# A change to a kernel

A Trainium2 kernel in Tile. Each change is traced through the code before it is run; then its result is given, and at the end why.

## The inputs

From the reference program:

~~~python
kernel_name = 'mk_conv_attn_hybrid_d4_conv_nhwc256_0fd46f'
~~~

The reference program's inputs, by name, type and shape:

~~~text
x: float32 [4, 32, 32, 256]
L0_conv_ln1_g: float32 [256]
L0_conv_ln1_b: float32 [256]
L0_conv_w_in: float32 [256, 512]
L0_conv_b_in: float32 [512]
L0_conv_conv_w: float32 [3, 3, 1, 512]
L0_conv_conv_b: float32 [512]
L0_conv_w_x: float32 [512, 144]
L0_conv_w_dt: float32 [16, 512]
L0_conv_dt_bias: float32 [512]
L0_conv_A_log: float32 [512, 64]
L0_conv_D_skip: float32 [512]
L0_conv_ln2_g: float32 [512]
L0_conv_ln2_b: float32 [512]
L0_conv_w_out: float32 [512, 256]
L0_conv_b_out: float32 [256]
L1_conv_w1: float32 [1, 1, 256, 128]
L1_conv_b1: float32 [128]
L1_conv_g1: float32 [128]
L1_conv_be1: float32 [128]
L1_conv_m1: float32 [128]
L1_conv_v1: float32 [128]
L1_conv_w2: float32 [3, 3, 4, 128]
L1_conv_b2: float32 [128]
L1_conv_g2: float32 [128]
L1_conv_be2: float32 [128]
L1_conv_m2: float32 [128]
L1_conv_v2: float32 [128]
L1_conv_w3: float32 [1, 1, 128, 256]
L1_conv_b3: float32 [256]
L2_attn_edge_index: int32 [2, 69632]
L2_attn_Wq: float32 [256, 256]
L2_attn_bq: float32 [256]
L2_attn_Wk: float32 [256, 256]
L2_attn_bk: float32 [256]
L2_attn_Wv: float32 [256, 256]
L2_attn_bv: float32 [256]
L2_attn_Wo: float32 [256, 256]
L2_attn_bo: float32 [256]
L2_attn_gamma: float32 [256]
L2_attn_beta: float32 [256]
L2_ffn_router_w: float32 [8, 256]
L2_ffn_w1: float32 [8, 256, 256]
L2_ffn_b1: float32 [8, 256]
L2_ffn_w2: float32 [8, 256, 256]
L2_ffn_b2: float32 [8, 256]
L3_attn_W_in: float32 [256, 1024]
L3_attn_b_in: float32 [1024]
L3_attn_W_conv: float32 [512, 512]
L3_attn_b_conv: float32 [512]
L3_attn_A_log: float32 [512, 16]
L3_attn_W_bc: float32 [512, 32]
L3_attn_b_bc: float32 [32]
L3_attn_W_dt: float32 [512, 512]
L3_attn_b_dt: float32 [512]
L3_attn_W_out: float32 [512, 256]
L3_attn_b_out: float32 [256]
L3_ffn_gate_w: float32 [256, 8]
L3_ffn_gate_b: float32 [8]
L3_ffn_W1: float32 [8, 256, 512]
L3_ffn_b1: float32 [8, 512]
L3_ffn_W2: float32 [8, 512, 256]
L3_ffn_b2: float32 [8, 256]
~~~

## The kernel

This version passes the check below. Parts that the changes do not touch are left out, as marked.

~~~python
from contextlib import ExitStack
from itertools import chain
# ... lines 3 to 9 stand in the diff
AF = mybir.ActivationFunctionType
ALU = mybir.AluOpType
AX = mybir.AxisListType
PSUM = bass.MemoryType.PSUM
DRAM = bass.MemoryType.DRAM
P = 128
NB = 4
L = 1024
TB = L // P
C = 256
DI = 512
DC = DI // P
# ... lines 22 to 27 stand in the diff
    ("front", 0, None), ("front", 1, None), ("front", 2, None), ("front", 3, None), ("middle", 0, (0, 0)),
    ("middle", 1, (0, 1)), ("middle", 2, (0, 2)), ("middle", 3, (0, 3)), ("last", 0, (3, 0)),
    ("last", 1, (3, 1)), ("last", 2, (3, 2)), ("last", 3, (3, 3)),
)
EARLY = 1
SAFE = 40.0
SCATTERED = 1
AHEAD = 12
LATEST = 5
DRAIN = 4
BETWEEN = 8
LEAD, LAG, TICKS = 0.0, 4.0, 2
VEC_PACKS = (
# ... lines 41 to 51 left out
    (("L2_ffn_b1", 16), ("L3_ffn_b1", 32)),
# ... lines 53 to 68 left out
def by_columns(per, fixed, of=0):
# ... lines 70 to 73 left out
class Metered:
    COST = {
# ... lines 76 to 83 left out
        "scalar": {"activation": by_columns(0.95, 0.18), "copy": by_columns(0.95, 0.18)},
        "gpsimd": {
            "tensor_tensor": by_columns(2.3, 0.06), "memset": by_columns(1.0, 0.1),
            "indirect_dma_start": lambda **_: 1.0,
# ... lines 88 to 91 left out
    def __getattr__(self, key):
        got = getattr(self.what, key)
        if self.name is None:
            return Metered(got, self.clock, key) if key in self.COST else got
        cost = self.COST[self.name].get(key)
        if cost is None:
            return got
        def run(*args, **kw):
            self.clock[self.name] += cost(*args, **kw)
            return got(*args, **kw)
        return run
class Wait(tuple):
    pass
END = object()
class Hybrid:
    def __init__(self, ctx, tc, a, out):
# ... lines 108 to 110 left out
        self.const = const = ctx.enter_context(tc.tile_pool(name="const", bufs=1))
        self.dram = ctx.enter_context(tc.tile_pool(name="dram", bufs=1, space=DRAM))
        self.ident = const.tile([P, P], F32, name="ident")
# ... lines 114 to 116 left out
        order = const.tile([P, NEXP], I32, name="order")
        nc.gpsimd.iota(order, pattern=[[-1, NEXP]], base=NEXP, channel_multiplier=0)
        self.order = const.tile([P, NEXP], F32, name="orderf")
# ... lines 120 to 124 left out
        self.x0 = const.tile([P, TB, C], F32, name="x0")
        nc.sync.dma_start(self.x0, self.image(a["x"].rearrange("b h w c -> (b h w) c"), 0))
        self.w_in0 = self.weight(const, "L0_conv_w_in", 2)
        self.vec = {}
        first = self.load_vectors(const, 0)
        for _ in self.norm(const, self.x0, TB, self.x0, "ln0"):
            pass
        with tc.tile_pool(name="vpsum", bufs=1, space=PSUM) as pp:
# ... lines 133 to 139 left out
    def keep(self, key, shape, dtype=F32):
        self.mem[key] = self.dram.tile(
            shape, dtype, name="_".join(str(k) for k in key)
        )
        return self.mem[key]
    def side_psum(self, pool):
        self.psum, self.turn = pool, 0
    def ps(self, name, shape=(P, 512), dtype=F32):
        self.turn += 1
        tag, bufs = (("s", 2), ("s", 2), ("acc", 1))[self.turn % 3]
        return self.psum.tile(list(shape), dtype, tag=tag, name=name, bufs=bufs)
    def pipe(self, items, *steps, cost=1.0, cut=False):
        items = list(items)
        for tick in range(len(items) + len(steps) - 1):
            for s in reversed(range(len(steps))):
                if 0 <= tick - s < len(items):
                    steps[s](items[tick - s])
                    if cut and s:
                        yield cost
            yield cost if tick < len(items) else 0.5
    def load_vectors(self, sp, n):
        nc, a, pack = self.nc, self.a, VEC_PACKS[n]
        rows = sum(k for _, k in pack)
# ... lines 163 to 175 left out
    def turn_vectors(self, n, stage, ps):
        rows = stage.shape[0]
# ... lines 178 to 184 left out
    def rows(self, name):
# ... lines 186 to 209 left out
    def norm(self, pool, src, n, out, tag):
        nc = self.nc
        mv = pool.tile([P, n, 2], F32, tag=tag + "_mv", name=tag + "_mv")
        def stats(j):
            st = pool.tile([P, 6], F32, tag=tag + "_st", name=tag + "_st", bufs=2)
            nc.vector.bn_stats(st, src[:, j, :])
            nc.vector.bn_aggr(mv[:, j, :], st)
        yield from self.pipe(range(n), stats, cost=0.8)
# ... lines 218 to 228 left out
    def turned(self, src, n, dst, gain=None):
        nc = self.nc
        def one(item):
            c, g = item
            ps = self.ps("ps_tr")
            for k in range(4):
                nc.tensor.transpose(
                    ps[:, k * P : (k + 1) * P], src[:, 4 * g + k, c * P : (c + 1) * P], self.ident
                )
            to = dst[:, c, g * 512 : (g + 1) * 512]
            if gain is None:
                nc.scalar.copy(to, ps)
            else:
                nc.scalar.activation(
                    to, ps, AF.Identity, bias=gain[1][:, c : c + 1], scale=gain[0][:, c : c + 1]
                )
        yield from self.pipe([(c, g) for c in range(2) for g in range(n // 4)], one, cost=0.8)
# ... lines 246 to 252 left out
    def mm(self, ps, w, src, chunks, cols):
        for k in range(chunks):
            self.nc.tensor.matmul(
                ps, lhsT=w(k), rhs=src[:, k, cols], start=(k == 0), stop=(k == chunks - 1)
            )
    def scan_setup(self, stage, name, n):
        nc, pool = self.nc, self.const
        G = P // n
# ... lines 261 to 269 left out
        for k, raw in raws.items():
            m = raw.shape[0]
            turned = stage.tile([m, P], F32, name=f"At{k}_" + name)
# ... lines 273 to 280 left out
        for s in range(3):
            rows = slice(32 * s, 32 * s + 32)
# ... lines 283 to 287 left out
        mine = stage.tile([P, G], F32, name="mine_" + name)
# ... lines 289 to 299 left out
    def scans(self, mp, psum):
        nc = self.nc
        units = []
        for scan in SCANS:
            G = P // self.states[scan[0]]
# ... lines 305 to 311 left out
        chunks, rows, waiting = {}, {}, []
# ... lines 313 to 317 left out
        def load_rows(scan):
            bct, n = self.mem["bc", *scan], self.states[scan[0]]
            both = mp.tile([P, 2, L], F32, tag="rows", name="rows", bufs=2)
# ... lines 321 to 363 left out
        def chunks_ahead(k, late=False):
            if not late and unit(k + AHEAD) and units[k + AHEAD][2:] == (0, 0, 0):
                waiting.append(k + AHEAD)
            while waiting:
# ... lines 368 to 374 left out
                chunk(waiting.pop(0))
# ... lines 376 to 385 left out
        def load(k):
            scan, d, c, i, j = units[k]
            n = self.states[scan[0]]
            G = P // n
# ... lines 390 to 395 left out
        def decay(k):
            scan, d, c, i, j = units[k]
            G = P // self.states[scan[0]]
# ... lines 399 to 402 left out
        def first(k):
# ... lines 404 to 407 left out
            G = P // self.states[scan[0]]
# ... lines 409 to 416 left out
        def pair(k):
# ... lines 418 to 425 left out
            for g in range(2):
                for j in range(2):
                    at = 32 * (2 * g + j)
# ... lines 429 to 483 left out
    def advance(self):
# ... lines 485 to 496 left out
        cost = next(self.stage, None)
# ... lines 498 to 500 left out
        if isinstance(cost, Wait):
            self.wait = tuple(cost)
        return cost
    def run(self):
# ... lines 505 to 508 left out
        with tc.tile_pool(name="scan", bufs=1) as mp, tc.tile_pool(
            name="scps", bufs=1, space=PSUM
        ) as psum, tc.tile_pool(name="sdps", bufs=1, space=PSUM) as side, tc.manual_schedule():
# ... lines 512 to 529 left out
    def steps(self, fp, key, w, src, chunks, bias, u, between=None):
# ... lines 531 to 534 left out
        got = {}
# ... lines 536 to 554 left out
        def add(item, by=nc.gpsimd):
            d, g = item
            r, e, one, l = got[item]
            nc.vector.scalar_tensor_tensor(e, one, -1.0, e, ALU.add, ALU.subtract)
            by.tensor_tensor(l, l, e, ALU.subtract)
            by.tensor_tensor(r, l, r, ALU.add)
            by.tensor_tensor(l, r, u[:, d, g * 512 : (g + 1) * 512], ALU.mult)
        def split(item):
# ... lines 563 to 565 left out
            X = fp.tile([P, 3, 512], BF16, tag="parts", name="parts", bufs=3)
            rest = tile2("x", 2)
# ... lines 568 to 571 left out
        def low(item, by=nc.gpsimd):
            rest, X = got[item]
            by.tensor_tensor(X[:, 2, :], rest, X[:, 1, :], ALU.subtract)
        def store(item):
            d, g = item
            _, X = got.pop(item)
# ... lines 578 to 582 left out
        items = [(d, g) for d in range(DC) for g in range(2)]
        if between is not None:
            ahead, items = items[:2], items[2:]
# ... lines 586 to 603 left out
        yield from self.pipe(items, project, add, split, low, store, cost=3.0)
    def prepare0(self, st):
        nc, vec = self.nc, self.vec
# ... lines 607 to 609 left out
        ps = self.ps("ps_b", (P, C))
# ... lines 611 to 625 left out
        ps = self.ps("ps_m", (P, C))
# ... lines 627 to 634 left out
    def front(self, b):
        nc, tc, vec = self.nc, self.tc, self.vec
        R, N = 16, 64
        key = (0, b)
        with tc.tile_pool(name=f"f{b}", bufs=1, side="right") as op:
# ... lines 640 to 643 left out
            with tc.tile_pool(name=f"fa{b}", bufs=1, side="right") as fp:
# ... lines 645 to 647 left out
                    x = fp.tile([P, TB, C], F32, name="x0")
# ... lines 649 to 699 left out
                            diag = fp.tile([P, 9, P], F32, tag="diag", name="diag", bufs=2)
# ... lines 701 to 737 left out
            with tc.tile_pool(name=f"fb{b}", bufs=1, side="right") as fp:
# ... lines 739 to 764 left out
    def image(self, flat, b):
        return flat[b * L : (b + 1) * L, :].rearrange("(j p) c -> p j c", p=P)
# ... lines 767 to 770 left out
    def back0(self, b, tb):
        nc, tc, vec = self.nc, self.tc, self.vec
        with tc.tile_pool(name=f"k{b}", bufs=1, side="right") as sp:
# ... lines 774 to 777 left out
            def fetch(d):
                nc.sync.dma_start(u[:, d, :], self.mem["u", 0, b, d])
                yield from self.scanned((0, b), [y[:, k, :] for k in range(DC)], d)
# ... lines 781 to 807 left out
            def stats(j):
                st = sp.tile([P, 6], F32, tag="b0st", name="b0st", bufs=2)
# ... lines 810 to 821 left out
            def add(j):
                nc.vector.scalar_tensor_tensor(
                    tb[:, j, :], got.pop(j)[:, :C], r[:, j : j + 1], tb[:, j, :], ALU.mult, ALU.add
                )
            yield from self.pipe(range(TB), project, add, cost=1.7)
    def prepare1(self, st):
        nc, vec = self.nc, self.vec
        G, CG = 32, 4
# ... lines 830 to 835 left out
        w2 = st.tile([P, 9, P], F32, name="w2")
# ... lines 837 to 864 left out
    def layer1(self, b, tb):
        nc, tc = self.nc, self.tc
        with tc.tile_pool(name=f"l1{b}", bufs=1, side="right") as fp:
            w1 = self.weight(fp, "L1_conv_w1", 2, self.a["L1_conv_w1"].rearrange("i j c m -> (i j c) m"))
            w3 = fp.tile([P, C], F32, name="w3")
            nc.sync.dma_start(w3, self.a["L1_conv_w3"].rearrange("i j c m -> (i j c) m"))
            w2 = fp.tile([P, 9, P], F32, name="w2_")
# ... lines 872 to 888 left out
            def conv(item):
# ... lines 890 to 902 left out
                if k == 8:
                    nc.scalar.activation(
                        h2[:, g * 512 : (g + 1) * 512], ps, AF.Relu,
                        bias=self.shift1[1], scale=self.scale1[1],
# ... lines 907 to 915 left out
            def add(j):
                tj = tb[:, 2 * j : 2 * j + 2, :]
                nc.vector.tensor_tensor(tj, got.pop(j), tj, ALU.add)
                nc.scalar.activation(tj, tj, AF.Relu)
            yield from self.pipe(range(TB // 2), up, add, cost=1.0)
    def mask_prepare(self):
# ... lines 922 to 924 left out
        full, rest = divmod(ne, P)
        self.mask = self.ctx.enter_context(
            tc.tile_pool(name="maskd", bufs=1, space=DRAM)
# ... lines 928 to 932 left out
        with tc.tile_pool(name="mprep", bufs=1) as mp:
            neg = mp.tile([P, 2048], F32, name="neg")
            nc.gpsimd.memset(neg, NEG)
            ends = mp.tile([P, 2, ne], F32, name="ends")
# ... lines 937 to 980 left out
            order = mp.tile([P, ne], F32, name="sorted")
            few = SCATTERS[0][1]
# ... lines 983 to 1011 left out
    def scatter(self):
        nc, tc = self.nc, self.tc
        ne = self.where.shape[1]
        def zeros(j):
            nc.gpsimd.indirect_dma_start(
                out=self.mask,
                out_offset=bass.IndirectOffsetOnAxis(ap=self.where[:, j : j + 1], axis=0),
                in_=self.zero,
                in_offset=None,
                bounds_check=L * L - 1,
                oob_is_err=False,
            )
        for i, (first, end) in enumerate(SCATTERS):
# ... lines 1025 to 1042 left out
    def prepare2(self, st):
        nc, vec = self.nc, self.vec
# ... lines 1045 to 1047 left out
        ps = self.ps("ps_bo", (P, C))
# ... lines 1049 to 1063 left out
        self.onesb = self.const.tile([P, P], BF16, name="onesb")
# ... lines 1065 to 1067 left out
    def attention(self, b, tb):
        nc, tc, vec = self.nc, self.tc, self.vec
        with tc.tile_pool(name=f"at{b}", bufs=1, side="right") as op:
# ... lines 1071 to 1079 left out
            with tc.tile_pool(name=f"aa{b}", bufs=1, side="right") as fp:
# ... lines 1081 to 1084 left out
                def project(item):
                    w, dst, bias, sc, c, g = item
# ... lines 1087 to 1092 left out
                yield from self.pipe(
# ... lines 1094 to 1100 left out
                    project, cost=1.7,
# ... lines 1102 to 1121 left out
            with tc.tile_pool(name=f"ab{b}", bufs=1, side="right") as fp:
                yield from self.shift(fp, qT, kT, mT, maskT, go, f"large{b}")
            with tc.tile_pool(name=f"ac{b}", bufs=1, side="right") as fp:
# ... lines 1125 to 1160 left out
    def finished(self, b, fp, tb, nh, att, xa, wo, tag=None):
# ... lines 1162 to 1184 left out
        ps = self.ps("ps_n3", (P, 2, 64))
# ... lines 1186 to 1196 left out
        with tc.If(go, preferred_fallthrough_block=True, label=label):
# ... lines 1198 to 1201 left out
    def row_max(self, fp, qT, kT, mT, mask):
# ... lines 1203 to 1206 left out
        got = {}
        yield 1.0
        def scores(item):
# ... lines 1210 to 1212 left out
            for i in range(2):
                rows = slice(64 * (hp % 2) + 32 * i, 64 * (hp % 2) + 32 * i + 32)
# ... lines 1215 to 1225 left out
        def largest(item):
            nb, hp, g = item
            two = got.pop(item)
# ... lines 1229 to 1231 left out
        yield from self.pipe(
            [(nb, hp, g) for nb in range(TB) for hp in range(4) for g in range(2)],
            scores, largest, cost=1.4,
        )
        m = fp.tile([P, TB, HEADS], F32, name="mneg")
        nc.vector.tensor_reduce(m, mx, AX.X, ALU.max, negate=True)
# ... lines 1238 to 1252 left out
        yield from self.pipe([(c, g) for c in range(2) for g in range(2)], turn, cost=0.8)
    def heads(self, fp, halves, qT, kT, v, maskT, mT):
        nc = self.nc
        got, acc = {}, {}
        def scores(step):
            nh, hp, kb = step
            qs = slice(nh * 512, (nh + 1) * 512)
            c, at = hp // 2, 64 * (hp % 2)
            alone = self.alone
            if alone:
                both = self.scan_psum.tile([P, 2, 512], F32, tag="x", name="ps_sx", bufs=2)
                two = [both[:, i, :] for i in range(2)]
            else:
                two = [self.psum.tile([P, 512], F32, tag="s", name="ps_sc", bufs=2) for _ in range(2)]
            rows = [slice(at + 32 * i, at + 32 * i + 32) for i in range(2)]
            for i in range(2):
                nc.tensor.matmul(
                    two[i], lhsT=kT[rows[i], c, kb * P : (kb + 1) * P], rhs=qT[rows[i], c, qs],
                    start=True, stop=False,
                )
            for i in range(2):
                nc.tensor.matmul(
                    two[i], lhsT=self.onesb[rows[i], :], rhs=mT[rows[i], c, qs],
# ... lines 1276 to 1278 left out
            for i in range(2):
                nc.tensor.matmul(
                    two[i], lhsT=self.identb, rhs=maskT[:, kb, qs], start=False, stop=True
                )
            if alone:
                nc.scalar.activation(p, both, AF.Exp)
                return
            for i in range(2):
                nc.scalar.activation(p[:, i, :], two[i], AF.Exp)
        def values(step):
            nh, hp, kb = step
            c, at = hp // 2, 64 * (hp % 2)
            if kb == 0:
                acc[0] = self.psum.tile([P, 512], F32, tag="acc", name="ps_at", bufs=1)
            p = got.pop(step)
# ... lines 1294 to 1301 left out
            if kb == TB - 1:
                raw, sums = halves[nh]
                nc.scalar.copy(raw[at : at + 64, c, :], acc[0][:64, :])
                nc.scalar.copy(sums[at : at + 64, c, :], acc[0][64:, :])
        return scores, values
    def projected(self, fp, nh, att, xa, wo, tag):
        nc = self.nc
        y = fp.tile([P, 4, C], F32, tag="y", name="y_at")
        got = {}
        def project(j):
            got[j] = ps = (
                self.psum.tile([P, 2, C], F32, tag=tag, name="ps_wo", bufs=2) if tag
                else self.ps("ps_wo", (P, 2, C))
# ... lines 1315 to 1322 left out
        def add(j):
            m = nh * 4 + 2 * j
            nc.vector.tensor_tensor(y[:, 2 * j : 2 * j + 2, :], got.pop(j), xa[:, m : m + 2, :], ALU.add)
        yield from self.pipe(range(2), project, add, cost=1.7)
        return y
    def normed(self, fp, tb, nh, y):
        nc = self.nc
        yield from self.norm(fp, y, 4, y, "lny")
        for j in range(0, 4, 2):
            yj, tj = y[:, j : j + 2, :], tb[:, nh * 4 + j : nh * 4 + j + 2, :]
            nc.gpsimd.tensor_tensor(yj, yj, self.gamma.unsqueeze(1).to_broadcast([P, 2, C]), ALU.mult)
# ... lines 1334 to 1336 left out
    def prepare_moe(self, st):
        nc, a = self.nc, self.a
        self.router, self.b2, raws = {}, {}, {}
        for which, router, b2 in (
            (2, "L2_ffn_router_w", "L2_ffn_b2"), (3, "L3_ffn_gate_w", "L3_ffn_b2")
        ):
            wr = self.const.tile([P, 2, NEXP], F32, name=f"wr{which}")
            if a[router].shape[0] == NEXP:
                raws[which] = st.tile([NEXP, C], F32, name=f"raw{which}")
                nc.sync.dma_start(raws[which], a[router])
            else:
                nc.sync.dma_start(wr, a[router].rearrange("(k p) e -> p k e", p=P))
            self.router[which] = wr
            self.b2[which] = self.const.tile([NEXP, C], F32, name=f"b2{which}")
            nc.sync.dma_start(self.b2[which], a[b2])
        self.gb = self.const.tile([P, NEXP], F32, name="gb")
        nc.sync.dma_start(
# ... lines 1354 to 1360 stand in the diff
                nc.tensor.transpose(
                    ps[:, k * NEXP : (k + 1) * NEXP], raw[:, k * P : (k + 1) * P],
                    self.ident[:NEXP, :NEXP],
                )
            nc.vector.tensor_copy(
                self.router[which].rearrange("p k e -> p (k e)"), ps[:, : 2 * NEXP]
            )
    def moe(self, which, b, tb, side="right", pause=False):
        nc, tc, a = self.nc, self.tc, self.a
        w1, w2, b1, hidden = (
            (a["L2_ffn_w1"], a["L2_ffn_w2"], self.vec["L2_ffn_b1"], 256) if which == 2
# ... lines 1372 to 1377 stand in the diff
            xT = (
                self.x0.rearrange("p (k j) c -> p k (j c)", k=2) if side == "left"
                else xp.tile([P, 2, L], F32, name="xTm")
# ... lines 1381 to 1390 stand in the diff
                we2 = op.tile([P, KH, C], F32, tag="we2", name="we2", bufs=2)
                nc.sync.dma_start(we2, w2[e].rearrange("(k p) n -> p k n", p=P))
                return we1, we2
            if not pause:
                begin()
            with tc.tile_pool(name=f"mg{which}{b}", bufs=1, side=side) as gp:
                xn = gp.tile([P, TB, C], F32, name="xnm")
                yield from self.norm(gp, tb, TB, xn, "lnm")
                self.passed.add(("normed", b))
                yield from self.turned(xn, TB, xT)
                lg = gp.tile([P, TB, NEXP], F32, name="lg")
                ps = self.ps("ps_lg", (P, TB, NEXP))
                for j in range(TB):
                    for k in range(2):
                        nc.tensor.matmul(
                            ps[:, j, :], lhsT=xT[:, k, j * P : (j + 1) * P],
                            rhs=self.router[which][:, k, :], start=(k == 0), stop=(k == 1),
                        )
                self.passed.add(("logits", b))
                yield 3.0
                if which == 2:
                    nc.vector.tensor_copy(lg, ps)
                else:
                    nc.vector.tensor_tensor(
                        lg, ps, self.gb.unsqueeze(1).to_broadcast([P, TB, NEXP]), ALU.add
                    )
                yield 0.5
                if which == 2:
                    for j in range(0, TB, 2):
# ... lines 1420 to 1427 stand in the diff
                    for k in range(4):
                        nc.tensor.transpose(
                            ps[:NEXP, k * P : (k + 1) * P], cw[:, 4 * g + k, :], self.ident
                        )
                    nc.scalar.copy(cT[:, g * 512 : (g + 1) * 512], ps[:NEXP, :])
                yield from self.pipe(range(2), turn, cost=0.8)
                got = {}
                def last(j):
                    got[j] = ps = self.ps("ps_b2", (P, 2, C))
                    for i in range(2):
                        m = 2 * j + i
                        nc.tensor.matmul(
                            ps[:, i, :], lhsT=cT[:, m * P : (m + 1) * P], rhs=self.b2[which],
                            start=True, stop=True,
                        )
                def add(j):
                    tj = tb[:, 2 * j : 2 * j + 2, :]
                    nc.vector.tensor_tensor(tj, got.pop(j), tj, ALU.add)
                yield from self.pipe(range(TB // 2), last, add, cost=1.0)
            if pause:
# ... lines 1448 to 1453 stand in the diff
                kind, e, g, i = item
                we1, we2 = weights[e]
                if kind == "h":
                    if i == 0:
                        hidden_of[e, g] = op.tile([P, KH, 512], F32, tag="h", name="h_m", bufs=2)
                        if g == 1 and e + 1 < NEXP:
                            weights[e + 1] = expert_weights(e + 1)
                    got[item] = ps = self.ps("ps_h")
                    self.mm(
                        ps, lambda k: we1[:, k, i * P : (i + 1) * P], xT, 2,
                        slice(g * 512, (g + 1) * 512),
                    )
                    return
                h = hidden_of[e, g]
                got[item] = ps = self.ps("ps_e", (P, 2, C))
                if beside:
                    got[item] = ps, op.tile([P, 2, C], F32, tag="ym", name="y_m", bufs=2)
                for s in range(2):
                    m = 2 * i + s
                    for f in range(KH):
                        nc.tensor.matmul(
                            ps[:, s, :], lhsT=h[:, f, m * P : (m + 1) * P], rhs=we2[:, f, :],
                            start=(f == 0), stop=(f == KH - 1),
                        )
            def two(item):
                kind, e, g, i = item
                if kind == "h":
                    nc.scalar.activation(
                        hidden_of[e, g][:, i, :], got.pop(item), AF.Gelu,
                        bias=b1[:, e * KH + i : e * KH + i + 1],
                    )
                    return
                if beside:
                    ps, y = got[item]
                    for s in range(2):
                        m = 4 * g + 2 * i + s
                        nc.scalar.activation(y[:, s, :], ps[:, s, :], AF.Copy, scale=cw[:, m, e : e + 1])
                    return
                ps = got.pop(item)
                for s in range(2):
                    m = 4 * g + 2 * i + s
                    nc.vector.scalar_tensor_tensor(
                        tb[:, m, :], ps[:, s, :], cw[:, m, e : e + 1], tb[:, m, :],
                        ALU.mult, ALU.add,
                    )
            def three(item):
                kind, e, g, i = item
                if kind == "h":
                    return
                m = 4 * g + 2 * i
                tj = tb[:, m : m + 2, :]
                nc.gpsimd.tensor_tensor(tj, tj, got.pop(item)[1], ALU.add)
            items = []
            blocks = [(e, g) for e in range(NEXP) for g in range(2)]
            for n in range(len(blocks) + 1):
                if n < len(blocks):
                    items += [("h", *blocks[n], i) for i in range(KH)]
                if n:
# ... lines 1512 to 1518 stand in the diff
            return gp.tile(full, F32, tag=tag, name=tag)
        def tile2(tag):
            return gp.tile([P, TB], F32, tag=tag, name=tag)
        def wide(x):
            return x.unsqueeze(2).to_broadcast(full)
        mx = tile2("r_mx")
        nc.vector.tensor_reduce(mx, lg, AX.X, ALU.max)
        nc.vector.tensor_tensor(lg, lg, wide(mx), ALU.subtract)
        nc.scalar.activation(lg, lg, AF.Exp)
        yield 0.5
        sm = tile2("r_sm")
        nc.vector.tensor_reduce(sm, lg, AX.X, ALU.add)
        nc.vector.reciprocal(sm, sm)
        nc.vector.tensor_tensor(lg, lg, wide(sm), ALU.mult)
        yield 0.5
# ... lines 1534 to 1540 stand in the diff
            )
            nc.vector.tensor_reduce(top, hot, AX.X, ALU.max)
            nc.vector.tensor_tensor(hot, hot, wide(top), ALU.is_equal)
            return hot
        one = best(lg, "r_one")
        yield 0.8
        rest = tile3("r_rest")
# ... lines 1548 to 1555 stand in the diff
            nc.vector.reciprocal(sm, sm)
            nc.vector.tensor_tensor(cw, cw, wide(sm), ALU.mult)
        yield 0.5
    def front3(self, b, tb):
        nc, tc, vec = self.nc, self.tc, self.vec
        N = 16
        key = (3, b)
        with tc.tile_pool(name=f"g{b}", bufs=1, side="right") as op:
            u = op.tile([P, DC, L], F32, name="u3")
            w_dt = self.weight(op, "L3_attn_W_dt", DC)
            w_bc = self.weight(op, "L3_attn_W_bc", DC)
            bbc = op.tile([2 * N, 1], F32, name="bbc")
            nc.sync.dma_start(bbc, self.a["L3_attn_b_bc"].rearrange("(p o) -> p o", o=1))
            with tc.tile_pool(name=f"ga{b}", bufs=1, side="right") as fp:
                xm = fp.tile([P, DC, L], F32, name="xm")
                w_cv = self.weight(fp, "L3_attn_W_conv", DC)
                with tc.tile_pool(name=f"gb{b}", bufs=1, side="right") as ip:
                    w_in = self.weight(ip, "L3_attn_W_in", 2)
                    xn = ip.tile([P, TB, C], F32, name="xn3")
                    xT = ip.tile([P, 2, L], F32, name="xT3")
                    yield from self.norm(ip, tb, TB, xn, "ln3")
                    yield from self.turned(xn, TB, xT)
                    nc.sync.dma_start(self.keep(("t", b), [P, TB, C]), tb)
                    def main(item):
                        d, g = item
                        cols = slice(g * 512, (g + 1) * 512)
                        ps = self.ps("ps_p3")
                        self.mm(ps, lambda k: w_in[:, k, d * P : (d + 1) * P], xT, 2, cols)
                        nc.scalar.activation(
                            xm[:, d, cols], ps, AF.Identity, bias=vec["L3_attn_b_in"][:, d : d + 1]
                        )
                    halves = [(d, g) for d in range(DC) for g in range(2)]
                    yield from self.pipe(halves, main, cost=1.7)
                    got = {}
                    def gate(item):
                        got[item] = ps = self.ps("ps_g3")
                        d, g = item
                        self.mm(
                            ps, lambda k: w_in[:, k, DI + d * P : DI + (d + 1) * P], xT, 2,
                            slice(g * 512, (g + 1) * 512),
                        )
                    def silu(item):
# ... lines 1598 to 1601 left out
                        for g in range(2):
                            nc.scalar.activation(
                                x[:, g * 512 : (g + 1) * 512], got.pop((d, g)), AF.Silu,
                                bias=vec["L3_attn_b_in"][:, DC + d : DC + d + 1],
                            )
                        got[d] = x
                    def store(item):
# ... lines 1609 to 1611 left out
                        nc.sync.dma_start(self.keep(("gate", b, d), [P, L]), got.pop(d))
                    yield from self.pipe(halves, gate, silu, store, cost=1.7)
                def conv(item):
                    got[item] = ps = self.ps("ps_c3")
                    d, g = item
                    self.mm(
                        ps, lambda k: w_cv[:, k, d * P : (d + 1) * P], xm, DC,
                        slice(g * 512, (g + 1) * 512),
                    )
                def silu(item):
# ... lines 1622 to 1624 left out
                    for g in range(2):
                        nc.scalar.activation(
                            u[:, d, g * 512 : (g + 1) * 512], got.pop((d, g)), AF.Silu,
                            bias=vec["L3_attn_b_conv"][:, d : d + 1],
                        )
                yield from self.pipe(halves, conv, silu, cost=3.4)
            with tc.tile_pool(name=f"gc{b}", bufs=1, side="right") as fp:
                last = b == NB - 1
# ... lines 1633 to 1636 left out
                def low(g):
                    cols = slice(g * 512, (g + 1) * 512)
                    ps = self.ps("ps_x3")
                    self.mm(ps[: 2 * N, :], lambda k: w_bc[:, k, :], u, DC, cols)
                    nc.scalar.activation(bct[:, cols], ps[: 2 * N, :], AF.Identity, bias=bbc)
# ... lines 1642 to 1650 left out
    def back3(self, b, tb, side="right", pause=False):
        nc, tc = self.nc, self.tc
        with tc.tile_pool(name=f"h{b}", bufs=1, side=side) as sp:
# ... lines 1654 to 1664 left out
            def fetch(d):
                nc.sync.dma_start(gate[d], self.mem["gate", b, d])
                yield from self.scanned((3, b), y, d)
            def gated(d):
                for g in range(2):
                    cols = slice(g * 512, (g + 1) * 512)
                    nc.gpsimd.tensor_tensor(y[d][:, cols], y[d][:, cols], gate[d][:, cols], ALU.mult)
                    yield 0.8
            yield 1.0
            yield from fetch(0)
# ... lines 1675 to 1681 left out
            for d in range(1, DC):
                yield from fetch(d)
# ... lines 1684 to 1690 left out
            def project(j):
                got[j] = ps = self.ps("ps_o3", (P, 2, C))
# ... lines 1693 to 1699 left out
            def add(j):
                tj = tb[:, 2 * j : 2 * j + 2, :]
                nc.vector.tensor_tensor(tj, got.pop(j), tj, ALU.add)
            if pause:
                for blocks, starts, ends in (
                    ((0,), "heads", "projected"), ((1, 2), "projected", "normed"),
                    ((3,), "logits", "routed"),
                ):
                    yield from self.until(starts, NB - 1)
# ... lines 1709 to 1711 left out
                    yield from self.until(ends, NB - 1)
# ... lines 1713 to 1715 left out
            else:
                yield from self.pipe(range(TB // 2), project, add, cost=3.4)
# ... lines 1718 to 1720 left out
    def setup(self):
        with self.tc.tile_pool(name="prep", bufs=1) as st:
            masks = self.mask_prepare()
            next(masks)
            stages = [self.load_vectors(st, n) for n in (1, 2)]
            self.tables = {}
            tables = [
                self.scan_setup(st, name, n) for name, n in (("L0_conv_A_log", 64), ("L3_attn_A_log", 16))
# ... lines 1729 to 1738 left out
            yield from masks
        self.sorted = True
        yield from self.scatter()
    def prepare(self):
        with self.tc.tile_pool(name="prepb", bufs=1, side="right") as st:
            parts = [
                part(st)
                for part in (self.prepare0, self.prepare1, self.prepare2, self.prepare_moe)
            ]
            for part in parts:
                next(part)
# ... lines 1750 to 1756 stand in the diff
            tb = tp.tile([P, TB, C], F32, name="tb")
            yield from self.back0(b, tb)
            yield from self.layer1(b, tb)
            if b < NB - 1:
                yield from self.attention(b, tb)
                yield from self.moe(2, b, tb)
            else:
                self.other = self.ahead(b - 1, "left", self.scan_pool)
                main = chain(self.attention(b, tb), self.moe(2, b, tb))
                yield from self.rest((yield from self.beside(main, self.other)))
            yield from self.front3(b, tb)
# ... lines 1768 to 1770 left out
    def beside(self, main, other, begin=lambda: True):
        held = None
        for cost in main:
            yield cost
# ... lines 1775 to 1780 left out
            elif isinstance(more, Wait):
# ... lines 1782 to 1787 left out
    def rest(self, other):
        for more in other or ():
            if more is END:
                return
            yield more
    def ahead(self, b, side, pool=None):
        with ExitStack() as stack:
            if pool is None:
                pool = stack.enter_context(self.tc.tile_pool(name=f"e{b}", bufs=2, side=side))
            tb = pool.tile([P, TB, C], F32, tag="rows", name="tb_rows", bufs=2 if pool is self.scan_pool else 1)
            yield from self.back3(b, tb, side, pool is self.scan_pool)
# ... lines 1799 to 1806 stand in the diff
            yield from self.beside(before, self.other)
            return
        if b == NB - 1:
            for more in self.other:
                if more is not END:
                    yield more
            return
        with self.tc.tile_pool(name=f"e{b}", bufs=1, side="right") as tp:
            tb = tp.tile([P, TB, C], F32, name="tb")
            yield from self.back3(b, tb)
            yield from self.moe(3, b, tb)
            self.nc.sync.dma_start(self.image(self.out, b), tb)
# ... lines 1819 to 1823 left out
_INS = [
# ... lines 1825 to 1834 left out
    "L3_attn_b_out", "L3_ffn_gate_w", "L3_ffn_gate_b", "L3_ffn_W1", "L3_ffn_b1", "L3_ffn_W2",
    "L3_ffn_b2",
]
def kernel(**inputs):
    import numpy as np
    import concourse.bacc as bacc
    from concourse.bass_utils import run_bass_kernel_spmd
    nc = bacc.Bacc("TRN2", target_bir_lowering=False, num_devices=1)
    arrays, aps = {}, {}
    for name in _INS:
        x = np.ascontiguousarray(inputs[name])
        arrays[f"in_{name}_dram"] = x
        aps[name] = nc.dram_tensor(
            f"in_{name}_dram", x.shape, mybir.dt.from_np(x.dtype), kind="ExternalInput"
        ).ap()
    out = nc.dram_tensor("out_0_dram", (NB, 32, 32, C), F32, kind="ExternalOutput").ap()
# ... lines 1851 to 1853 left out
    return r.results[0]["out_0_dram"]
~~~

## The check

Each version is built for the chip and then run in the instruction-level simulator with its race detector on. The run must end, and the outputs must be finite and agree with the reference within bounds. A version can fail by a data race, a semaphore race, a deadlock, NaN or inf, wrong values, a read of memory that it has not written, or a refusal by the build. The simulator fills memory that was never written with NaN and refuses most reads of bytes that still belong to an earlier tile. Tile gives a tile its slot at its first write; tiles of one tag take their slots in the order in which the code first writes them, while other ready work may be reordered; a deadlock over slots is found when the kernel is built.

## Change 1, to the kernel above

~~~diff
--- before.py
+++ after.py
@@ -3,7 +3,8 @@
 import concourse.bass as bass
 import concourse.tile as tile
 from concourse import mybir
-from concourse.masks import make_block_diagonal, make_identity
+from concourse.bass_types import dram_disjoint_views
+from concourse.masks import make_block_diagonal, make_identity, make_upper_triangular
 F32 = mybir.dt.float32
 BF16 = mybir.dt.bfloat16
 I32 = mybir.dt.int32
@@ -22,6 +23,8 @@
 HEADS, HD = 8, 32
 NEXP = 8
 NEG = -1.0e30
+FEW = 256
+PILES = (2 * L + NEXP * (FEW - 1)) // FEW
 SCATTERS = ((0, 64), (64, 96), (96, 160), (160, 288), (288, 544))
 SCANS = ((0, 0), (0, 1), (3, 0), (0, 2), (3, 1), (0, 3), (3, 2), (3, 3))
 STAGES = (
@@ -1354,7 +1357,22 @@
             self.gb, a["L3_ffn_gate_b"].rearrange("(o e) -> o e", o=1).to_broadcast([P, NEXP])
         )
         self.bout3 = self.rows("L3_attn_b_out")
+        self.earlier = self.const.tile([P, P], BF16, name="earlier")
+        make_upper_triangular(nc, self.earlier, diag=False)
+        count = st.tile([P, PILES], I32, name="counti")
+        nc.gpsimd.iota(count, pattern=[[1, PILES]], base=0, channel_multiplier=0)
+        self.count = self.const.tile([P, PILES], F32, name="count")
+        self.one8 = self.const.tile([P, NEXP], F32, name="one8")
+        zeros = st.tile([P, 2, C], F32, name="zeros")
+        nc.gpsimd.memset(zeros, 0.0)
+        self.piled = self.keep(("piled",), [PILES * FEW, C])
         yield
+        nc.vector.tensor_copy(self.count, count)
+        nc.vector.memset(self.one8, 1.0)
+        for t in range(PILES):
+            nc.sync.dma_start(self.pile(self.piled, t), zeros)
+            if t % 3 == 2:
+                yield
         for which, raw in raws.items():
             ps = self.ps("ps_r", (P, C))
             for k in range(2):
@@ -1372,6 +1390,7 @@
             else (a["L3_ffn_W1"], a["L3_ffn_W2"], self.vec["L3_ffn_b1"], 512)
         )
         KH = hidden // P
+        few = which == 3 and b >= NB - 2
         beside = b < (NB - 1 if which == 2 else NB - 2)
         with ExitStack() as stack:
             xp = stack.enter_context(tc.tile_pool(name=f"mx{which}{b}", bufs=1, side=side))
@@ -1381,10 +1400,12 @@
             )
             cw = xp.tile([P, TB, NEXP], F32, name="cw")
             weights, op = {}, None
+            spots = self.spots(xp) if few else None
             def begin():
                 nonlocal op
                 op = stack.enter_context(tc.tile_pool(name=f"m{which}{b}", bufs=1, side=side))
-                weights[0] = expert_weights(0)
+                if not few:
+                    weights[0] = expert_weights(0)
             def expert_weights(e):
                 we1 = op.tile([P, 2, hidden], F32, tag="we1", name="we1", bufs=2)
                 nc.sync.dma_start(we1, w1[e].rearrange("(k p) n -> p k n", p=P))
@@ -1420,8 +1441,10 @@
                         tj = tb[:, j : j + 2, :]
                         nc.gpsimd.tensor_tensor(tj, tj, xn[:, j : j + 2, :], ALU.add)
                         yield 0.6
-                yield from self.route(gp, lg, cw, which == 2)
+                yield from self.route(gp, lg, cw, which == 2, spots)
                 self.passed.add(("routed", b))
+                if few:
+                    yield from self.places(gp, xn, cw, *spots)
                 cT = gp.tile([NEXP, L], F32, name="cT")
                 def turn(g):
                     ps = self.ps("ps_ct")
@@ -1448,6 +1471,9 @@
                 yield END
                 begin()
             self.passed.add(("route", b))
+            if few:
+                yield from self.piles(op, b, tb, *spots)
+                return
             hidden_of = {}
             got = {}
             def one(item):
@@ -1512,7 +1538,201 @@
                     items += [("o", *blocks[n - 1], i) for i in range(2)]
             steps = (one, two, three) if beside else (one, two)
             yield from self.pipe(items, *steps, cost=2.6 if which == 2 else 3.4)
-    def route(self, gp, lg, cw, renorm):
+    def pile(self, rows, t):
+        return rows[t * FEW : (t + 1) * FEW, :].rearrange("(i p) c -> p i c", p=P)
+    def spots(self, xp):
+        picks = xp.tile([P, 2, TB, NEXP], F32, name="picks")
+        slot = xp.tile([P, 2, TB], I32, name="slot")
+        share = xp.tile([P, 2, TB], F32, name="share")
+        whose = xp.tile([P, PILES], I32, name="whose")
+        bias = xp.tile([P, PILES, 4], F32, name="bias")
+        return picks, slot, share, whose, bias
+    def places(self, gp, xn, cw, picks, slot, share, whose, bias):
+        nc = self.nc
+        both = gp.tile([P, TB, NEXP], BF16, name="bothb")
+        nc.vector.tensor_tensor(both, picks[:, 0], picks[:, 1], ALU.add)
+        ps = self.ps("ps_rk", (P, TB + 1, NEXP))
+        for j in range(TB):
+            nc.tensor.matmul(
+                ps[:, j, :], lhsT=self.earlier, rhs=both[:, j, :], start=True, stop=(j == 0)
+            )
+            for k in range(j):
+                nc.tensor.matmul(
+                    ps[:, j, :], lhsT=self.onesb, rhs=both[:, k, :], start=False, stop=(k == j - 1)
+                )
+        for j in range(TB):
+            nc.tensor.matmul(
+                ps[:, TB, :], lhsT=self.onesb, rhs=both[:, j, :], start=(j == 0), stop=(j == TB - 1)
+            )
+        yield 2.0
+        part = gp.tile([P, 2, TB, NEXP], F32, name="part")
+        nc.vector.tensor_tensor(
+            part, picks, cw.unsqueeze(1).to_broadcast([P, 2, TB, NEXP]), ALU.mult
+        )
+        nc.vector.tensor_reduce(share, part, AX.X, ALU.add)
+        over = gp.tile([P, NEXP, L // FEW], F32, name="over")
+        limits = gp.tile([P, L // FEW], F32, name="limits")
+        nc.vector.tensor_scalar(limits, self.count[:, : L // FEW], float(FEW), None, ALU.mult)
+        n = [P, NEXP, L // FEW]
+        nc.vector.tensor_tensor(
+            over, ps[:, TB, :].unsqueeze(2).to_broadcast(n), limits.unsqueeze(1).to_broadcast(n),
+            ALU.is_gt,
+        )
+        piles, ends, first = (gp.tile([P, NEXP], F32, name=x) for x in ("piles", "ends", "first"))
+        nc.vector.tensor_reduce(piles, over, AX.X, ALU.add)
+        nc.vector.tensor_tensor_scan(ends, self.one8, piles, 0.0, ALU.mult, ALU.add)
+        nc.vector.tensor_tensor(first, ends, piles, ALU.subtract)
+        at = gp.tile([P, TB, NEXP], F32, name="at")
+        nc.vector.scalar_tensor_tensor(
+            at, first.unsqueeze(1).to_broadcast([P, TB, NEXP]), float(FEW), ps[:, :TB, :],
+            ALU.mult, ALU.add,
+        )
+        nc.vector.tensor_tensor(
+            part, picks, at.unsqueeze(1).to_broadcast([P, 2, TB, NEXP]), ALU.mult
+        )
+        spot = gp.tile([P, 2, TB], F32, name="spot")
+        nc.vector.tensor_reduce(spot, part, AX.X, ALU.add)
+        nc.vector.tensor_copy(slot, spot)
+        yield 1.0
+        views = dram_disjoint_views(self.piled, 2 * TB)
+        for j in range(TB):
+            for c in range(2):
+                nc.gpsimd.indirect_dma_start(
+                    out=views[2 * j + c],
+                    out_offset=bass.IndirectOffsetOnAxis(ap=slot[:, c, j : j + 1], axis=0),
+                    in_=xn[:, j, :], in_offset=None, bounds_check=PILES * FEW - 1, oob_is_err=False,
+                )
+            if j == 0:
+                n = [P, PILES, NEXP]
+                mine = gp.tile(n, F32, name="mine")
+                nc.vector.tensor_tensor(
+                    mine, ends.unsqueeze(1).to_broadcast(n), self.count.unsqueeze(2).to_broadcast(n),
+                    ALU.is_le,
+                )
+                expert = gp.tile([P, PILES], F32, name="expert")
+                nc.vector.tensor_reduce(expert, mine, AX.X, ALU.add)
+                nc.vector.tensor_scalar(expert, expert, float(NEXP - 1), None, ALU.min)
+                nc.vector.tensor_copy(whose, expert)
+                nc.vector.tensor_scalar(expert, expert, -1.0, float(NEXP), ALU.mult, ALU.add)
+                nc.vector.tensor_tensor(
+                    mine, expert.unsqueeze(2).to_broadcast(n), self.order.unsqueeze(1).to_broadcast(n),
+                    ALU.is_equal,
+                )
+                m = [P, PILES, 4, NEXP]
+                own = gp.tile(m, F32, name="own")
+                nc.vector.tensor_tensor(
+                    own, mine.unsqueeze(2).to_broadcast(m),
+                    self.vec["L3_ffn_b1"].rearrange("p (e i) -> p i e", i=4).unsqueeze(1).to_broadcast(m),
+                    ALU.mult,
+                )
+                nc.vector.tensor_reduce(bias, own, AX.X, ALU.add)
+            if j % 2:
+                yield 0.5
+    def piles(self, op, b, tb, picks, slot, share, whose, bias):
+        nc = self.nc
+        w1, w2 = self.a["L3_ffn_W1"], self.a["L3_ffn_W2"]
+        results = self.keep(("results", b), [PILES * FEW, C])
+        reuse = self.x0.rearrange("p (k j) c -> p k j c", k=4)
+        rows, weights, turned, hidden, got = {}, {}, {}, {}, {}
+        def fetch(t):
+            if t < PILES:
+                rows[t] = x = op.tile([P, 2, C], F32, tag="rows", name="rows_m", bufs=3)
+                nc.sync.dma_start(x, self.pile(self.piled, t))
+        def layer(i, t):
+            if t < PILES:
+                e = nc.sync.value_load(whose[:1, t : t + 1], min_val=0, max_val=NEXP - 1)
+                w = op.tile([P, (2, 4)[i], (4 * P, C)[i]], F32, tag=f"we{i}", name=f"we{i}", bufs=2)
+                nc.sync.dma_start(
+                    w, (w1, w2)[i][bass.ds(e, 1)].rearrange("o (k p) n -> p (o k) n", p=P)
+                )
+                weights[i, t] = w
+        def one(item):
+            kind, t, i = item
+            if kind == "t":
+                x = rows.pop(t)
+                got[item] = ps = self.ps("ps_gx", (P, 2, FEW))
+                for c in range(2):
+                    for k in range(2):
+                        nc.tensor.transpose(
+                            ps[:, c, k * P : (k + 1) * P], x[:, k, c * P : (c + 1) * P], self.ident
+                        )
+            elif kind == "h":
+                we1, x = weights[0, t], turned[t]
+                if i == 0:
+                    hidden[t] = op.tile([P, 4, FEW], F32, tag="h", name="h_m", bufs=2)
+                got[item] = ps = self.ps("ps_h", (P, 2, FEW))
+                for k in range(2):
+                    f = 2 * i + k
+                    self.mm(
+                        ps[:, k, :], lambda k: we1[:, k, f * P : (f + 1) * P], x, 2, slice(0, FEW)
+                    )
+            else:
+                we2, h = weights[1, t], hidden[t]
+                got[item] = ps = self.ps("ps_e", (P, 2, C))
+                for k in range(2):
+                    for f in range(4):
+                        nc.tensor.matmul(
+                            ps[:, k, :], lhsT=h[:, f, k * P : (k + 1) * P], rhs=we2[:, f, :],
+                            start=(f == 0), stop=(f == 3),
+                        )
+        def two(item):
+            kind, t, i = item
+            if kind == "t":
+                fetch(t + 2)
+                turned[t] = reuse[:, t % 2].rearrange("p j c -> p (j c)").rearrange(
+                    "p (k n) -> p k n", k=2
+                )
+                nc.scalar.copy(turned[t], got.pop(item))
+            elif kind == "h":
+                ps = got.pop(item)
+                for k in range(2):
+                    f = 2 * i + k
+                    nc.scalar.activation(
+                        hidden[t][:, f, :], ps[:, k, :], AF.Gelu, bias=bias[:, t, f : f + 1]
+                    )
+                if i == 1:
+                    layer(0, t + 2)
+            else:
+                y = reuse[:, 2 + t % 2]
+                ps = got.pop(item)
+                if b == NB - 1:
+                    nc.vector.tensor_copy(y, ps)
+                else:
+                    nc.scalar.copy(y, ps)
+                nc.sync.dma_start(self.pile(results, t), y)
+                layer(1, t + 2)
+        items = []
+        for t in range(PILES + 2):
+            def have(kind, n, i):
+                if 0 <= n < PILES:
+                    items.append((kind, n, i))
+            have("t", t, 0)
+            have("h", t - 1, 0)
+            have("h", t - 1, 1)
+            have("o", t - 2, 0)
+        for t in range(2):
+            fetch(t)
+            for i in range(2):
+                layer(i, t)
+        yield 0.5
+        yield from self.pipe(items, one, two, cost=2.0)
+        def gather(j):
+            got[j] = x = op.tile([P, 2, C], F32, tag="rows", name="rows_m", bufs=3)
+            for c in range(2):
+                nc.gpsimd.indirect_dma_start(
+                    out=x[:, c, :], out_offset=None, in_=results,
+                    in_offset=bass.IndirectOffsetOnAxis(ap=slot[:, c, j : j + 1], axis=0),
+                    bounds_check=PILES * FEW - 1, oob_is_err=False,
+                )
+        def add(j):
+            x = got.pop(j)
+            for c in range(2):
+                nc.vector.scalar_tensor_tensor(
+                    tb[:, j, :], x[:, c, :], share[:, c, j : j + 1], tb[:, j, :], ALU.mult, ALU.add
+                )
+            nc.sync.dma_start(self.image(self.out, b)[:, j, :], tb[:, j, :])
+        yield from self.pipe(range(TB), gather, lambda j: None, add, cost=2.0)
+    def route(self, gp, lg, cw, renorm, spots=None):
         nc = self.nc
         full = [P, TB, NEXP]
         def tile3(tag):
@@ -1534,7 +1754,7 @@
         def best(probs, tag):
             top = tile2(tag + "_m")
             nc.vector.tensor_reduce(top, probs, AX.X, ALU.max)
-            hot = tile3(tag)
+            hot = spots[0][:, int(tag == "r_two")] if spots else tile3(tag)
             nc.vector.tensor_tensor(hot, probs, wide(top), ALU.is_equal)
             nc.vector.tensor_tensor(
                 hot, hot, self.order.unsqueeze(1).to_broadcast(full), ALU.mult
@@ -1548,8 +1768,8 @@
         nc.vector.scalar_tensor_tensor(rest, one, -2.0, lg, ALU.mult, ALU.add)
         two = best(rest, "r_two")
         yield 0.8
-        nc.vector.tensor_tensor(one, one, two, ALU.add)
-        nc.vector.tensor_tensor(cw, lg, one, ALU.mult)
+        nc.vector.tensor_tensor(rest, one, two, ALU.add)
+        nc.vector.tensor_tensor(cw, lg, rest, ALU.mult)
         if renorm:
             nc.vector.tensor_reduce(sm, cw, AX.X, ALU.add)
             nc.vector.tensor_scalar(sm, sm, 1e-12, None, ALU.max)
@@ -1750,7 +1970,7 @@
                 yield 0.5
             for part in parts:
                 for _ in part:
-                    pass
+                    yield 1.0
                 yield 3.0
     def middle(self, b):
         with self.tc.tile_pool(name=f"t{b}", bufs=1, side="right") as tp:
@@ -1799,8 +2019,9 @@
             if pool is self.scan_pool:
                 yield from self.until("route", NB - 1)
             yield from self.moe(3, b, tb, side, True)
-            self.nc.sync.dma_start(self.image(self.out, b), tb)
-            yield 1.0
+            if b < NB - 2:
+                self.nc.sync.dma_start(self.image(self.out, b), tb)
+                yield 1.0
     def last(self, b):
         if b == NB - 2:
             self.other, before = self.ahead(b + 1, "right"), self.other
~~~

### Trace

1. Diff, hunk by hunk.
- Imports: `dram_disjoint_views`, `make_upper_triangular`.
- Constants: `FEW = 256`, and `PILES` = (2048 + 2040)//256 = 15.
- `prepare_moe`: const tiles `earlier` (bf16), `count`, `one8`; DRAM tile `piled` [3840, 256]; 15 zero DMAs.
- `moe`: `few` for layer 3, images 2 and 3; tiles from `spots`; calls to `places` and `piles`.
- New `pile`, `spots`, `places`, `piles`. The pool tags of the last are rows(3), we0(2), we1(2), h(2), and it uses `x0` and DRAM `results`.
- `route`: picks go into `spots[0]`, and the sum goes to `rest`.
- `prepare`: yields inside the parts.
- `ahead`: the output DMA only for b < 2.

2. Is 15 piles enough? The sum of ceil(n_e/256) with total 2048 over 8 experts is at most floor((2048+8·255)/256) = 15. Each n_e ≤ 1024, since a token picks an expert once, so the four limits 0, 256, 512, 768 in `limits` count ceil(n_e/256) exactly. The largest slot is below 3840, which matches `bounds_check=PILES * FEW - 1`.

3. Ranks. `earlier` with `diag=False` should hold 1 where the row is less than the column. Then `lhsT=self.earlier` gives token m the count of tokens k < m in its block, and `onesb` adds the full blocks before it. j=0 has one matmul with start and stop. j=7 has one start and seven more, the last with k=6 stopping. The tile is 72 fp32 columns, one bank. The Trainium skill on PSUM says a start clears the bits of the whole bank but not its data. Each group here finishes before the next starts, so no open group loses its sum. Counts up to 1024 are exact in fp32. The fill of `onesb` is in left-out lines; its use as a lhsT beside `mT` fits all ones.

4. Slots. The scan with `one8` and `piles` gives inclusive ends; `first` subtracts the expert's own. For counts 300, 200: piles 2, 1; ends 2, 3; first 0, 2; expert 1 starts at row 512. `picks[:,0]` and `picks[:,1]` name different experts, because `rest` is lg − 2·one, so all 2048 slots differ. Duplicate scatter indices do not arise.

5. Does `route` still preserve the first pick? The old line wrote `one` in place and would have spoiled `picks[:,0]`. The new line writes `rest` after `best(rest, "r_two")` has read it. For layer 2, `spots` is None and the arithmetic is the same.

6. Expert of a pile. `whose[t]` counts ends ≤ t, capped at 7. With ends 2,3,…: t=0→0, t=1→0, t=2→1. `order` holds 8−e, and `expert` becomes 8−e, so the `is_equal` selects the right one. Piles past the total use expert 7 on finite rows that nobody gathers. `own` is [P,15,4,8], three free dims, with b1 read as e·4+i, the layout that `moe` uses with KH=4.

7. Operand legality. `over` and `at` each take one PSUM tensor, and the other input is in SBUF. Indirect DMAs touch SBUF and DRAM only. The [P,1] int32 offsets are written by `tensor_copy(slot, spot)`. `value_load` reads `whose[:1, t:t+1]`, int32, written in the j == 0 branch of `places` before `piles`. The `(o k)` merge has o stride 256·512 = 2·128·512, so it merges.

8. Pipe in `piles`. Round T: t(T), h(T−1,0), h(T−1,1), o(T−2). Each tick runs `two` of the previous item before `one` of the current.
- Start: rows and both layers for t=0,1 are loaded. Round 0 transposes pile 0. Its `two` runs with the next item's `one`: it fetches pile 2 and fills `turned[0]` in quarter 0 of `x0`, before h(0,0) reads it in round 1.
- Middle, T=7: t(7) writes quarter 1, last read by h(5) in round 6. h(6) takes the hidden slot of 4, read by o(4) in round 6. `layer(0, 8)` comes after both h matmuls of 6, and `layer(1, 7)` after o(5).
- Last: T=16 runs o(14); loads beyond 14 are skipped. y alternates quarters 2 and 3.

9. Do the rows slots hang? Three bufs: fetches 0, 1, 2 are live with pile 0 read before fetch 3. In the tail, `add(j-2)` precedes `gather(j)` in a tick, and its reads free that slot. No wait points forward.

10. PSUM tiles across yields: `ps_rk` is held over one `yield 2.0`, then read by VectorE. Interleaved generators could rotate through the three slots, yet one main step between allocates about one tile. Image 2's `places` comes after `until("route", NB - 1)`, by which point attention's long-held acc tile is gone. Its reads depend on nothing behind them.

11. Is any row of `piled` unwritten? Zeros go to t = 0..14, two [128,256] blocks each, all 3840 rows. `results` is fully written by the 15 piles before any gather. Scatter reads `xn[:, j, :]`, the same normalized rows that `turned` fed to the dense experts. Whether `dram_disjoint_views` keeps the dependency against reads of `self.piled` itself is library behaviour that the Trainium skill does not say; its name promises only that the views are disjoint from each other.

12. Is sharing `piled` between images 2 and 3 safe? `last(2)` runs `self.beside(before, self.other)`: `before` is image 2 resuming after its END with `piles`, and `other` is image 3, whose `places` scatters into `piled` before its own END. If that scatter were written before image 2's last `fetch(14)`, image 2 would get image 3's rows. `fetch(14)` comes in `two(("t",12,0))`, about tick 47 of 61. Image 3 must first pass back3, whose last `fetch(3)` waits on the end of scan (3,3), then project four pairs, norm eight, turn four, do logits and route: roughly 25 or more steps after the scan. Image 2 starts `piles` some time after scan (3,2) is done, with the whole of scan (3,3) still ahead. The pacing lines of `beside` and `advance` are left out; the printed waits leave a margin but do not close it. When the order holds, Tile's tracked write-after-read orders the DMAs.

13. `x0`: image 2's `xT` (side left) is last read at its logits, before END. Image 3 takes its own xT on the right, and its `piles` comes after its END, when image 2's generator is exhausted in `last(3)`. Tile orders these by access history.

14. Space: op now takes 6 + 8 + 8 + 8 = 30 KiB against 8 + 8 + 16 = 32 KiB dense. Small tiles add a few KiB in gp and under 1 KiB in xp and const. `zeros` adds 2 KiB in prepb. Growth is small and the total is not printed.

15. Output: images 2 and 3 store row blocks j in `add`; images 0 and 1 keep their stores. `cT` still adds the b2 term from `cw`. All four images are written once.

16. Weighing. Arithmetic, slots and operands close. The riskiest new access is the second scatter into `piled` against image 2's fetches, held by the wait of `yield from self.scanned((3, b), y, d)` in back3 and the steps after it. Second is the tracking through the disjoint views. Neither shows a certain failure; a pass is forecast, with wrong values the likeliest miss.

Verdict before the run: it passes the check (chance of passing: 66 in 100).

### Result

The version passed the check.

## Why change 1 passed

A near version deadlocked:

~~~text
DeadlockException: Deadlock detected!
Tile we2_35451 (needed by I-35452, InstDMACopy from kernel.py::1646) is waiting for a slot of tag 'we2' (without tag= or offset=, a tile's tag is its name) of pool 'm32' (bufs=2); all of that tag's slots are held by we2_35416, we2_35431.
If the tiles on a line above must be live at the same time, raise bufs= for their tag or give some of them another tag.
  line 2068, in kernel: with tile.TileContext(nc) as tc:
~~~

From that version to this one (the hunks that bear on the fault; 2 others are left out):

~~~diff
--- before.py
+++ after.py
@@ -1636,14 +1636,15 @@
         rows, weights, turned, hidden, got = {}, {}, {}, {}, {}
         def fetch(t):
-            if t >= PILES:
-                return
-            rows[t] = x = op.tile([P, 2, C], F32, tag="rows", name="rows_m", bufs=3)
-            nc.sync.dma_start(x, self.pile(self.piled, t))
-            e = nc.sync.value_load(whose[:1, t : t + 1], min_val=0, max_val=NEXP - 1)
-            we1 = op.tile([P, 2, 4 * P], F32, tag="we1", name="we1", bufs=2)
-            nc.sync.dma_start(we1, w1[bass.ds(e, 1)].rearrange("o (k p) n -> p (o k) n", p=P))
-            we2 = op.tile([P, 4, C], F32, tag="we2", name="we2", bufs=2)
-            nc.sync.dma_start(we2, w2[bass.ds(e, 1)].rearrange("o (k p) n -> p (o k) n", p=P))
-            weights[t] = we1, we2
+            if t < PILES:
+                rows[t] = x = op.tile([P, 2, C], F32, tag="rows", name="rows_m", bufs=3)
+                nc.sync.dma_start(x, self.pile(self.piled, t))
+        def layer(i, t):
+            if t < PILES:
+                e = nc.sync.value_load(whose[:1, t : t + 1], min_val=0, max_val=NEXP - 1)
+                w = op.tile([P, (2, 4)[i], (4 * P, C)[i]], F32, tag=f"we{i}", name=f"we{i}", bufs=2)
+                nc.sync.dma_start(
+                    w, (w1, w2)[i][bass.ds(e, 1)].rearrange("o (k p) n -> p (o k) n", p=P)
+                )
+                weights[i, t] = w
         def one(item):
             kind, t, i = item
@@ -1691,7 +1691,9 @@
                         hidden[t][:, f, :], ps[:, k, :], AF.Gelu, bias=bias[:, t, f : f + 1]
                     )
-            elif i == 1:
+                if i == 1:
+                    layer(0, t + 2)
+            else:
                 y = reuse[:, 2 + t % 2]
-                ps = got.pop(("o", t))
+                ps = got.pop(item)
                 if b == NB - 1:
                     nc.vector.tensor_copy(y, ps)
@@ -1699,4 +1701,5 @@
                     nc.scalar.copy(y, ps)
                 nc.sync.dma_start(self.pile(results, t), y)
+                layer(1, t + 2)
         items = []
         for t in range(PILES + 2):
@@ -1706,11 +1709,12 @@
             have("t", t, 0)
             have("h", t - 1, 0)
+            have("h", t - 1, 1)
             have("o", t - 2, 0)
-            have("h", t - 1, 1)
-            have("o", t - 2, 1)
         for t in range(2):
             fetch(t)
+            for i in range(2):
+                layer(i, t)
         yield 0.5
-        yield from self.pipe(items, one, two, cost=1.7)
+        yield from self.pipe(items, one, two, cost=2.0)
         def gather(j):
             got[j] = x = op.tile([P, 2, C], F32, tag="rows", name="rows_m", bufs=3)
~~~

The place most likely to break is the reuse of two-buffer weight slots. Round T of `piles` handles t(T), h(T−1), o(T−2), so pile 0's second-layer weights are last read in round 2.

In the near version `fetch(t)` loaded rows, we1 and we2 together. The printed `two` calls `fetch(t + 2)` after pile t's transposes, so pile 2's `we2` was requested in round 0, before o(0) and o(1) were written. The message fits: `we2_35451` in pool `m32` waits while `we2_35416` and `we2_35431` hold both slots. These are likely piles 2, 0 and 1.

In the passing version `layer(0, t + 2)` runs only under `if i == 1:` after both h products of t. `layer(1, t + 2)` follows o(t)'s matmuls and result store. Each request therefore comes after its slot's last reader. Only `rows`, with bufs=3, stays in `fetch`.

A safe order follows from code and message: inside `tc.manual_schedule()`, put a tile's first write after the last read of the tile whose slot it needs. The near version broke this order for `we1` as well, since `fetch(2)` came before the h products of pile 0, yet the message names only `we2`; an early first write therefore need not deadlock by itself. The remaining link of the cycle is not named; likely the blocked load holds up other loads on the sync queue that work ahead of o(0) needs.

On a chip. No chip run of this version is shown, and a pass in the simulator leaves that open.

The trace in hindsight. The forecast was right. Step 8 decided it: `layer(0, 8)` after the h matmuls of 6 and `layer(1, 7)` after o(5), with both orders recounted as true. Step 9 closes `rows`, but one detail is false: with three bufs, `gather(j)` takes the slot of `gather(j-3)`, freed by `add(j-3)` one tick earlier, not by `add(j-2)`.

Step 8's order was not ranked as the riskiest point; step 16 put the second scatter there.

False: step 12, "about tick 47 of 61". Item t(12) has index 1 + 3 + 4·10 = 44, so `fetch(14)` runs at tick 45 from zero, of 61.

Step 12's margin, step 10's rotation claim and step 11's view tracking rested on left-out lines or a guess. The pass settles them for this version and these inputs in the check only.

To carry over. When loads are issued ahead into a tag with few bufs under manual scheduling, check for each tag separately that the new tile's first write comes after the last read of the tile whose slot it takes.
